# A change to a kernel

A Trainium2 kernel in raw Bass for eight cores. Each change is traced through the code before it is run; then its result is given, and at the end why.

## The inputs

From the reference program:

~~~python
kernel_name = 'mk_seq_preln_d1_jaxref_1024_9ae068'
~~~

The reference program's inputs, by name, type and shape, before any split over the cores:

~~~text
L0_attn_hidden_states: float32 [8, 4096, 1024]
L0_attn_W_qkv: float32 [1024, 4096]
L0_attn_W_g: float32 [1024, 2048]
L0_attn_W_proj: float32 [2048, 1024]
L0_attn_decay: float32 [8]
L0_ffn_ln_g: float32 [1024]
L0_ffn_ln_b: float32 [1024]
L0_ffn_bn_g: float32 [1024]
L0_ffn_bn_b: float32 [1024]
L0_ffn_bn_mean: float32 [1024]
L0_ffn_bn_var: float32 [1024]
L0_ffn_Wr: float32 [1024, 8]
L0_ffn_br: float32 [8]
L0_ffn_W_down: float32 [8, 1024, 64]
L0_ffn_b_down: float32 [8, 64]
L0_ffn_W_up: float32 [8, 64, 1024]
L0_ffn_b_up: float32 [8, 1024]
~~~

## The kernel

This version passes the check below. Parts that the changes do not touch are left out, as marked.

~~~python
import contextlib
import numpy as np
import ml_dtypes
import concourse.bass as bass
import concourse.mybir as mybir
from concourse.bass_utils import run_bass_kernel_spmd
F32 = mybir.dt.float32
BF16 = mybir.dt.bfloat16
I32 = mybir.dt.int32
AF = mybir.ActivationFunctionType
ALU = mybir.AluOpType
AX = mybir.AxisListType
T, D, HH = 4096, 1024, 8
NT = T // 128
KF = D // 128
# ... lines 16 to 22 stand in the diff
        if i < NT:
            order += [(nb, i) for nb in range(4)]
        if i >= 2:
            order += [("p0", i - 2), ("p1", i - 2)]
# ... lines 27 to 35 stand in the diff
    d_x = nc.dram_tensor("x", [NT, 128, D], F32, kind="ExternalInput").ap()
    d_w = nc.dram_tensor("wqkvg", [128, NB, KF, 512], F32, kind="ExternalInput").ap()
    d_wp = nc.dram_tensor("wproj", [128, 16, D], F32, kind="ExternalInput").ap()
    d_tabs = nc.dram_tensor("tabs", [NT, 2, 128, 1024], BF16, kind="ExternalInput").ap()
    d_ident = nc.dram_tensor("ident_d", [128, 128], BF16, kind="ExternalInput").ap()
# ... lines 41 to 47 stand in the diff
    w_sb = A("w_sb", [128, NB, KF, 512], BF16)
    wp_sb = A("wp_sb", [128, 16, D], BF16)
    x_sb = [A(f"x{i}", [128, D], F32) for i in range(4)]
    tabq = A("tabq", [128, 1024], BF16)
    tabk = A("tabk", [128, 1024], BF16)
    z_sb = A("z_sb", [128, D], BF16)
    zT = [A(f"zT{i}", [128, D], BF16) for i in range(2)]
# ... lines 55 to 58 left out
    qr = A("qr", [128, 1024], BF16)
    kr = [A(f"kr{i}", [128, 1024], BF16) for i in range(2)]
    qT = A("qT", [128, 1024], BF16)
    kT = A("kT", [128, 1024], BF16)
# ... lines 63 to 65 left out
    ao = aog[:, 0, :]
    ggT = aog[:, 1, :]
# ... lines 68 to 71 left out
    ident = A("ident", [128, 128], BF16)
    tri = A("tri", [128, 128], BF16)
    cst = A("cst", [128, C_N], F32)
# ... lines 75 to 92 left out
    a_t = A("a_t", [128, NT], F32)
    na_t = A("na_t", [128, NT], F32)
# ... lines 95 to 99 left out
    sm = A("sm", [128, 40], F32)
    idx = A("idx", [128, 2], I32)
    gb = A("gb", [64, 2], F32)
    xs2 = ([w_sb[:, t // 2, (t % 2) * 4:(t % 2) * 4 + 4, :].rearrange("p k n -> p (k n)").bitcast(F32)
            for t in range(24)]
           + [wp_sb[:, 2 * (t - 24):2 * (t - 24) + 2, :].rearrange("p k n -> p (k n)").bitcast(F32)
              for t in range(24, 28)]
           + [x_sb[t % 4][:] for t in range(28, 32)])
# ... lines 108 to 116 stand in the diff
    PA = [nc.alloc_psum_tensor(f"PA{i}", [128, 512], F32) for i in range(3)]
    PT = [nc.alloc_psum_tensor(f"PT{i}", [128, 1024], BF16) for i in range(2)]
    PS = nc.alloc_psum_tensor("PS", [128, 512], F32)
    PO = [nc.alloc_psum_tensor(f"PO{i}", [128, 512], F32) for i in range(2)]
    PY = [PA[0], PA[1], PO[0], PO[1]]
    names = ["cst", "ld", "pows", "cset", "mask", "bnr", "cab",
# ... lines 123 to 130 stand in the diff
             "h_mm", "relu", "y_mm", "y_add", "out_st"]
    names += [f"w_in{i}" for i in range(NB)] + [f"wp_in{i}" for i in range(4)]
    names += [f"x_in{i}" for i in range(4)] + [f"xp_out{i}" for i in range(4)]
    names += ["tabq_in", "tabk_in"] + [f"xq_in{t}" for t in range(28)]
    def a_free(n):
        if n < 3:
            return None
        nb, t = A_ORDER[n - 3]
# ... lines 139 to 144 stand in the diff
        S = {n: stack.enter_context(nc.semaphore(n)) for n in names}
        block = stack.enter_context(nc.Block())
        @block.sync
        def _(E):
            E.dma_start(out=x_sb[0][:], in_=d_x[0]).then_inc(S["x_in0"], 16)
            E.dma_start(out=cst[:], in_=d_cst).then_inc(S["cst"], 16)
            E.dma_start(out=ident[:], in_=d_ident).then_inc(S["cst"], 16)
            E.dma_start(out=tri[:], in_=d_tri).then_inc(S["cst"], 16)
# ... lines 153 to 163 left out
            def tr_z(t):
                E.wait_ge(S["z"], t + 1)
                if t >= 2:
                    E.wait_ge(S["a_mm"], A_SEQ[(11, t - 2)] + 1)
                E.dma_start_transpose(out=zT[t % 2][:].rearrange("p (k n) -> p k n", n=128), in_=z_sb[:]
                                      ).then_inc(S[f"zT{t % 2}"], 16)
            def tr_q(t):
                E.wait_ge(S["qr"], t + 1)
                if t > 0:
                    E.wait_ge(S["o_mm"], 4 * t)
                E.dma_start_transpose(out=qT[:].rearrange("p (k n) -> p k n", n=128), in_=qr[:]
                                      ).then_inc(S["qT"], 16)
            def tr_k(t):
                E.wait_ge(S["kr"], t + 1)
                if t > 0:
                    E.wait_ge(S["s_mm"], 2 * t)
                E.dma_start_transpose(out=kT[:].rearrange("p (k n) -> p k n", n=128), in_=kr[t % 2][:]
                                      ).then_inc(S["kT"], 16)
            def tr_g(t, h):
                E.wait_ge(S["gg"], 2 * t + h + 1)
                if t > 0 and h == 0:
# ... lines 185 to 198 stand in the diff
                if i >= 1:
                    tr_g(i - 1, 0)
                    tr_g(i - 1, 1)
                if i >= 2 and i + 2 < NT:
                    load_x(i + 2)
            for t in range(24):
# ... lines 205 to 212 stand in the diff
                E.dma_start(out=xs2[t], in_=d_xp[t]).then_inc(S[f"xq_in{t}"], 16)
            for t in range(NT):
                E.wait_ge(S["y_add"], 2 * t + 2)
                E.dma_start(out=d_out[t], in_=xs2[t]).then_inc(S["out_st"], 16)
            E.wait_ge(S["out_st"], 16 * NT)
        @block.gpsimd
        def _(E):
# ... lines 220 to 223 left out
            def load_wp(j):
                E.wait_ge(S[f"w_in{6 + j}"], 16)
                E.dma_start(out=wp_sb[:, 4 * j:4 * j + 4], in_=d_wp[:, 4 * j:4 * j + 4]
                            ).then_inc(S[f"wp_in{j}"], 16)
            def ln1(t):
                E.wait_ge(S["mv1"], t + 1)
                E.tensor_scalar(r1t[:], mv1[:, 1:2], EPS, None, ALU.add).then_inc(S["r1t"], 1)
# ... lines 231 to 234 left out
            def gn(t):
                E.wait_ge(S["gmv"], t + 1)
                E.tensor_tensor(gve[:], gmv[:, :, 1], e2[:], ALU.add).then_inc(S["gve"], 1)
# ... lines 238 to 241 left out
            def ln2(t):
                E.wait_ge(S["mv2"], t + 1)
                E.tensor_scalar(a2t[:], mv2[:, 1:2], 1.0 + EPS, EPS * EPS, ALU.mult, ALU.add
                                ).then_inc(S["a2t"], 1)
                E.wait_ge(S["a2t"], t + 1)
                E.tensor_tensor(a_t[:, t:t + 1], a2t[:], nhalf[:, 0:1], ALU.pow).then_inc(S["a2r"], 1)
                E.wait_ge(S["a2r"], t + 1)
                E.tensor_scalar(na_t[:, t:t + 1], mv2[:, 0:1], a_t[:, t:t + 1], -1.0, ALU.mult, ALU.mult
# ... lines 250 to 255 left out
            E.wait_ge(S["cst"], 48)
            E.tensor_scalar(ct[:], cst[:, C_BNV:C_BNV + 8], EPS, None, ALU.add).then_inc(S["cset"], 1)
# ... lines 258 to 260 left out
            E.tensor_scalar(e2[:], e2[:], EPS, None, ALU.mult).then_inc(S["cset"], 1)
            E.wait_ge(S["cset"], 3)
            for nb in range(6, NB):
# ... lines 264 to 271 left out
                if i >= 2:
                    ln2(i - 2)
            E.wait_ge(S["idx"], 1)
            E.indirect_dma_start(out=wd_f, out_offset=None, in_=d_wd,
# ... lines 276 to 282 stand in the diff
            def block_qkvg(t, nb):
                n = A_SEQ[(nb, t)]
# ... lines 285 to 291 stand in the diff
                for k in range(KF):
                    mm = E.matmul(PA[n % 3][:], zT[t % 2][:, k * 128:(k + 1) * 128], w_sb[:, nb, k, :],
                                  start=(k == 0), stop=(k == KF - 1))
# ... lines 295 to 301 stand in the diff
                    for j in range(4):
                        E.wait_ge(S[f"wp_in{j}"], 16)
                sem, val = a_free(n)
                E.wait_ge(S[sem], val)
                for vt in range(16):
# ... lines 307 to 324 stand in the diff
                    h = 4 * s + hh
                    mm = E.matmul(PS[:, hh * 128:(hh + 1) * 128], kT[:, h * 128:(h + 1) * 128],
                                  qT[:, h * 128:(h + 1) * 128], start=True, stop=True)
                mm.then_inc(S["s_mm"], 1)
            def outputs(t, p):
                E.wait_ge(S["sT"], 2 * t + p // 2 + 1)
                if p == 0:
                    E.wait_ge(S["a_ev"], NB * t + 8)
                if t > 0:
                    E.wait_ge(S["st"], 4 * t)
                if p >= 2:
                    E.wait_ge(S["ao"], 4 * t + p - 1)
                for hh in range(2):
# ... lines 338 to 340 left out
                    if t > 0:
                        mm = E.matmul(PO[p % 2][:, hh * 256:(hh + 1) * 256], qT[:, h * 128:(h + 1) * 128],
                                      U[:, h * 256:(h + 1) * 256], start=False, stop=True)
                mm.then_inc(S["o_mm"], 1)
            def state(t, p):
                if p < 2:
                    E.wait_ge(S["ao"], 4 * t + 3 + p)
                else:
                    E.wait_ge(S["st"], 4 * t + p - 1)
                for hh in range(2):
                    h = 2 * p + hh
                    mm = E.matmul(PO[p % 2][:, hh * 256:(hh + 1) * 256],
                                  kr[t % 2][:, h * 128:(h + 1) * 128],
# ... lines 354 to 359 stand in the diff
                    if i >= 1:
                        outputs(i - 1, nb)
                if i >= 2:
                    block_proj(i - 2, 0)
                    block_proj(i - 2, 1)
                for nb in range(4, 8):
# ... lines 366 to 373 stand in the diff
                scores(i, 1)
            for p in range(4):
                outputs(NT - 1, p)
            block_proj(NT - 2, 0)
# ... lines 378 to 386 stand in the diff
            E.wait_ge(S["xadd"], 2 * NT)
            for k in range(KF):
# ... lines 389 to 403 stand in the diff
                mm = E.matmul(PA[2][0:64, 32:33], wd_f[:, k * 64:(k + 1) * 64],
                              cst[:, C_LNB + k:C_LNB + k + 1], start=(k == 0), stop=(k == KF - 1))
            mm.then_inc(S["b_mm"], 1)
            def h_mm(g):
                E.wait_ge(S["zt2"], 4 * g + 4)
# ... lines 409 to 413 left out
                for k in range(KF):
                    mm = E.matmul(PS[0:64, :], wd_bf[:, k * 64:(k + 1) * 64], zt2[g % 3][:, k, :],
                                  start=(k == 0), stop=(k == KF - 1))
                mm.then_inc(S["h_mm"], 1)
            def y_mm(t):
                g = t // 4
                if t % 4 == 0:
# ... lines 421 to 427 stand in the diff
                    m = 2 * t + n
# ... lines 429 to 435 stand in the diff
            for t in range(NT):
                if t % 4 == 0 and t > 0 and t // 4 + 1 < 8:
                    h_mm(t // 4 + 1)
                y_mm(t)
                if t + 12 < NT:
                    ty(t + 12)
        @block.vector
        def _(E):
# ... lines 444 to 449 left out
                E.wait_ge(S["bst"], t + 1)
                if t > 0:
                    E.wait_ge(S["r1"], t)
                E.bn_aggr(mv1[:], bst[:].rearrange("p a b -> p (a b)")).then_inc(S["mv1"], 1)
# ... lines 454 to 460 stand in the diff
                sv = src[:].rearrange("p (h two r) -> p h two r", two=2, r=64)
                c4 = tab[:, 0:512].rearrange("p (h r) -> p h r", r=64).unsqueeze(2).broadcast_to([128, 8, 2, 64])
                s4 = tab[:, 512:1024].rearrange("p (h r) -> p h r", r=64).unsqueeze(2).broadcast_to([128, 8, 2, 64])
                t1 = rt1[:].rearrange("p (h two r) -> p h two r", two=2, r=64)
                t2 = rt2[:].rearrange("p (h two r) -> p h two r", two=2, r=64)
                dv = dst[:].rearrange("p (h two r) -> p h two r", two=2, r=64)
                E.tensor_tensor(t1, sv, c4, ALU.mult)
                E.tensor_tensor(t2, sv, s4, ALU.mult).then_inc(S[half], 1)
                E.wait_ge(S[half], t + 1)
                E.tensor_tensor(dv[:, :, 0], t1[:, :, 0], t2[:, :, 1], ALU.subtract)
                E.tensor_tensor(dv[:, :, 1], t1[:, :, 1], t2[:, :, 0], ALU.add).then_inc(S[done], 1)
            def rotq(t):
                E.wait_ge(S["a_ev"], NB * t + 2)
# ... lines 474 to 480 stand in the diff
                E.wait_ge(S["tabk_in"], 16 * (t + 1))
# ... lines 482 to 488 stand in the diff
                if t > 0 and p == 0:
                    E.wait_ge(S["gmv"], t)
                E.bn_stats(gst[:, 2 * p, :], ao[:, p * 512:p * 512 + 256])
                E.bn_stats(gst[:, 2 * p + 1, :], ao[:, p * 512 + 256:p * 512 + 512]).then_inc(S["gst"], 1)
# ... lines 493 to 499 left out
            def gn_apply(t, half):
                E.wait_ge(S["grs"], t + 1)
                for h in range(4 * half, 4 * half + 4):
                    last = E.tensor_scalar(ao[:, h * 256:(h + 1) * 256], ao[:, h * 256:(h + 1) * 256],
                                           gmv[:, h, 0:1], grs[:, h:h + 1], ALU.subtract, ALU.mult)
                last.then_inc(S["gna"], 1)
            def gating(t, half):
                E.wait_ge(S["gna"], 2 * t + half + 1)
                E.wait_ge(S["a_ev"], NB * t + 12)
                s = slice(half * 1024, (half + 1) * 1024)
                E.tensor_tensor(ao[:, s], ao[:, s], gate[:, t % 2, s], ALU.mult).then_inc(S["gg"], 1)
            def x_add(t, h):
                n = A_SEQ[(f"p{h}", t)]
                s = slice(h * 512, (h + 1) * 512)
                E.wait_ge(S["a_mm"], n + 1)
                E.tensor_tensor(x_sb[t % 4][:, s], PA[n % 3][:], x_sb[t % 4][:, s], ALU.add
# ... lines 516 to 526 left out
            def z_sum(t):
# ... lines 528 to 532 left out
                E.scalar_tensor_tensor(zacc[:], x_sb[t % 4][:], a_t[:, t:t + 1], zacc[:],
                                       ALU.mult, ALU.add).then_inc(S["zacc"], 1)
            def state(t, p):
                E.wait_ge(S["kv_mm"], 4 * t + p + 1)
                if t > 0:
                    E.wait_ge(S["st"], 4 * (t - 1) + p + 1)
                for hh in range(2):
# ... lines 540 to 544 left out
                    else:
                        last = E.scalar_tensor_tensor(u, u, dc[:, h:h + 1], kv, ALU.mult, ALU.add)
                last.then_inc(S["st"], 1)
            def masked(t, s):
                E.wait_ge(S["s_mm"], 2 * t + s + 1)
                if t > 0:
                    E.wait_ge(S["o_mm"], 4 * (t - 1) + 2 * s + 2)
                E.tensor_tensor(sT[:, s * 512:(s + 1) * 512], PS[:], mask[:, s * 512:(s + 1) * 512],
                                ALU.mult).then_inc(S["sT"], 1)
# ... lines 554 to 557 left out
            E.wait_ge(S["cst"], 48)
            E.wait_ge(S["pows"], 4)
            for h in range(HH):
                E.tensor_scalar(mask[:, h * 128:(h + 1) * 128], tri[:], ndc[:, h:h + 1], None, ALU.mult
                                ).then_inc(S["mask"], 1)
            E.wait_ge(S["bnr"], 1)
            E.tensor_tensor(cA[:], cA[:], cst[:, C_BNG:C_BNG + 8], ALU.mult).then_inc(S["cab"], 1)
            E.tensor_sub(cB[:], cst[:, C_LNB:C_LNB + 8], cst[:, C_BNM:C_BNM + 8]).then_inc(S["cab"], 1)
            E.wait_ge(S["cab"], 2)
            E.tensor_tensor(cB[:], cB[:], cA[:], ALU.mult).then_inc(S["cab"], 1)
            E.tensor_tensor(cA[:], cA[:], cst[:, C_LNG:C_LNG + 8], ALU.mult).then_inc(S["cab"], 1)
            E.wait_ge(S["cab"], 4)
# ... lines 570 to 575 stand in the diff
                if 1 <= i <= NT:
                    gn_stats(i - 1, 0)
                    gn_stats(i - 1, 1)
                if i < NT:
# ... lines 580 to 582 left out
                    gn_stats(i - 1, 3)
                    gn_aggr(i - 1)
                if i < NT:
                    rotk(i)
# ... lines 587 to 592 stand in the diff
                    gating(NT - 1, 1)
                if i >= 2:
                    x_add(i - 2, 0)
                if 1 <= i < NT:
# ... lines 597 to 609 left out
                    state(i - 1, 2)
                    state(i - 1, 3)
                if i < NT:
                    masked(i, 0)
# ... lines 614 to 637 stand in the diff
            E.wait_ge(S["cab"], 5)
            E.scalar_tensor_tensor(zb[:], PA[2][:, 0:8], sm[:, 0:1], cA[:], ALU.add, ALU.mult
                                   ).then_inc(S["zb0"], 1)
            E.wait_ge(S["zb0"], 1)
            E.tensor_add(zb[:], zb[:], cB[:]).then_inc(S["zb"], 1)
            norm2(9)
            E.wait_ge(S["lg_mm"], 1)
            E.tensor_tensor(sm[:, 8:16], PA[2][:, 16:24], cst[:, C_BR:C_BR + 8], ALU.add
                            ).then_inc(S["lg"], 1)
            E.wait_ge(S["lg"], 1)
            E.reduce_max(sm[:, 1:2], sm[:, 8:16], AX.X).then_inc(S["mx"], 1)
            E.wait_ge(S["mx"], 1)
            E.tensor_scalar(sm[:, 2:3], sm[:, 1:2], -1.0, None, ALU.mult).then_inc(S["nmx"], 1)
            E.wait_ge(S["ex"], 1)
            E.tensor_scalar(sm[:, 24:32], sm[:, 16:24], 1.0, None, ALU.is_ge).then_inc(S["oh"], 1)
            E.wait_ge(S["oh"], 1)
            E.tensor_tensor(sm[:, 32:40], sm[:, 24:32], cst[:, C_EROW:C_EROW + 8], ALU.mult
                            ).then_inc(S["ohm"], 1)
            E.wait_ge(S["ohm"], 1)
# ... lines 657 to 663 stand in the diff
            E.reciprocal(sm[:, 5:6], sm[:, 4:5]).then_inc(S["gbc"], 1)
            norm2(11)
            E.wait_ge(S["wd_in"], 16)
            E.tensor_tensor(wd_bf.rearrange("p (k n) -> p k n", n=64),
                            wd_f.rearrange("p (k n) -> p k n", n=64),
                            cst[:, C_LNG:C_LNG + 8].unsqueeze(2).broadcast_to([128, 8, 64]), ALU.mult
                            ).then_inc(S["wd_bf"], 1)
            E.wait_ge(S["wu_in"], 16)
            E.wait_ge(S["b_mm"], 1)
            E.tensor_tensor(gb[:, 0:1], PA[2][0:64, 32:33], wu_f[0:64, 1024:1025], ALU.add
                            ).then_inc(S["bsum"], 1)
# ... lines 675 to 687 stand in the diff
                E.wait_ge(S["y_mm"], m + 1)
                if n == 0:
# ... lines 690 to 703 stand in the diff
                if nb < 4:
                    if t > 0 and nb % 2 == 0:
                        E.wait_ge(S["qr" if nb == 0 else "kr"], t)
                    dst = (qn if nb < 2 else kn)[:, (nb % 2) * 512:(nb % 2 + 1) * 512]
                    E.activation(dst, PA[n % 3][:], AF.Copy).then_inc(S["a_ev"], 1)
                elif nb < 8:
                    if t >= 2 and nb == 4:
                        E.wait_ge(S["kv_mm"], 4 * (t - 1))
                    h = 2 * (nb - 4)
                    E.activation(v_sb[:, t % 2, h * 256:(h + 1) * 256], PA[n % 3][:, 0:256], AF.Copy,
                                 scale=dneg[:, h:h + 1])
                    E.activation(v_sb[:, t % 2, (h + 1) * 256:(h + 2) * 256], PA[n % 3][:, 256:512],
                                 AF.Copy, scale=dneg[:, h + 1:h + 2]).then_inc(S["a_ev"], 1)
                else:
                    if t >= 2 and nb == 8:
                        E.wait_ge(S["gg"], 2 * (t - 1))
                    E.activation(gate[:, t % 2, (nb - 8) * 512:(nb - 7) * 512], PA[n % 3][:], AF.Silu
                                 ).then_inc(S["a_ev"], 1)
            def ev_o(t, p):
                E.wait_ge(S["o_mm"], 4 * t + p + 1)
                if t > 0 and p == 0:
                    E.wait_ge(S["ggT0"], 16 * t)
                    E.wait_ge(S["ggT1"], 16 * t)
                E.activation(ao[:, p * 512:(p + 1) * 512], PO[p % 2][:], AF.Copy).then_inc(S["ao"], 1)
            E.wait_ge(S["cst"], 48)
            E.activation(ld[:], cst[:, C_DEC:C_DEC + 8], AF.Ln).then_inc(S["ld"], 1)
            E.wait_ge(S["ld"], 1)
            E.activation(dneg[:], ld[:], AF.Exp, scale=cst[:, C_J:C_J + 1]).then_inc(S["pows"], 1)
            E.activation(e2[:], ld[:], AF.Exp, scale=cst[:, C_J2:C_J2 + 1]).then_inc(S["pows"], 1)
# ... lines 733 to 738 stand in the diff
                    if i >= 1:
# ... lines 740 to 747 stand in the diff
                if t < 28:
                    E.wait_ge(S[f"xq_in{t}"], 16)
                E.wait_ge(S["a2"], t + 1)
# ... lines 751 to 757 stand in the diff
            def ev_y(t):
                g = t // 4
                E.wait_ge(S["ty_mm"], t + 1)
                if t % 4 == 0:
                    if g == 0:
                        E.wait_ge(S["o_mm"], 4 * NT)
                        E.wait_ge(S["kv_mm"], 4 * (NT - 1))
                    elif g == 1:
                        E.wait_ge(S["gg"], 2 * NT)
                    elif g == 2:
                        E.wait_ge(S["a_mm"], A_SEQ[("p1", NT - 1)] + 1)
# ... lines 769 to 775 stand in the diff
                if g == 0:
                    E.wait_ge(S["gb"], 1)
                    E.wait_ge(S["o_mm"], 4 * NT)
                if g >= 2:
                    E.wait_ge(S["y_mm"], 8 * (g - 1))
# ... lines 781 to 812 stand in the diff
    return nc
def _host_constants():
    bf = ml_dtypes.bfloat16
    QK_DIM, SCALE_BASE = 1024, 512.0
    dim_half = QK_DIM // 2
    base_scale = ((np.arange(0, QK_DIM, 2) + 0.4 * QK_DIM) / (1.4 * QK_DIM)).astype(np.float64)
    pos = np.arange(T, dtype=np.float64)
    scale = (base_scale[None, :] ** (pos[:, None] / SCALE_BASE))
    inv_freq = 1.0 / 10000.0 ** (np.arange(dim_half) / dim_half)
    sinus = pos[:, None] * inv_freq[None, :]
    sin, cos = np.sin(sinus), np.cos(sinus)
    dkinv = (QK_DIM // HH) ** -0.5
    tabs = np.concatenate([cos * scale * dkinv, sin * scale * dkinv,
                           cos / scale, sin / scale], axis=1).astype(np.float32).astype(bf)
    ident = np.eye(128, dtype=np.float32).astype(bf)
    tri = np.triu(np.ones((128, 128), np.float32)).astype(bf)
    return tabs, ident, tri
_QKPERM = None
def _qk_perm():
    global _QKPERM
    if _QKPERM is None:
# ... lines 834 to 837 left out
        _QKPERM = np.asarray(perm)
    return _QKPERM
def _col8(v):
    return np.ascontiguousarray(np.asarray(v, np.float32).reshape(8, 128).T)
def kernel(L0_attn_hidden_states, L0_attn_W_qkv, L0_attn_W_g, L0_attn_W_proj,
           L0_attn_decay, L0_ffn_ln_g, L0_ffn_ln_b, L0_ffn_bn_g, L0_ffn_bn_b,
           L0_ffn_bn_mean, L0_ffn_bn_var, L0_ffn_Wr, L0_ffn_br, L0_ffn_W_down,
           L0_ffn_b_down, L0_ffn_W_up, L0_ffn_b_up):
    x = np.asarray(L0_attn_hidden_states, np.float32)
    Wqkv = np.asarray(L0_attn_W_qkv, np.float32)
    Wg = np.asarray(L0_attn_W_g, np.float32)
    Wproj = np.asarray(L0_attn_W_proj, np.float32)
    perm = _qk_perm()
    w = np.concatenate([Wqkv[:, 0:1024][:, perm], Wqkv[:, 1024:2048][:, perm], Wqkv[:, 2048:4096], Wg],
                       axis=1)
    wqkvg = np.ascontiguousarray(w.reshape(KF, 128, NB, 512).transpose(1, 2, 0, 3))
    wproj = np.ascontiguousarray(Wproj.reshape(16, 128, D).transpose(1, 0, 2))
    tabs, ident, tri = _host_constants()
    tabs = np.ascontiguousarray(tabs.reshape(NT, 128, 2, 1024).transpose(0, 2, 1, 3))
    Wr = np.asarray(L0_ffn_Wr, np.float32)
    p = np.arange(128, dtype=np.float32)
    cst = np.zeros((128, C_N), np.float32)
    cst[:, C_DEC:C_DEC + 8] = np.asarray(L0_attn_decay, np.float32).reshape(1, 8)
    cst[:, C_J] = -p
    cst[:, C_J2] = -2.0 * (p + 128.0)
    cst[:, C_LNG:C_LNG + 8] = _col8(L0_ffn_ln_g)
    cst[:, C_LNB:C_LNB + 8] = _col8(L0_ffn_ln_b)
    cst[:, C_BNM:C_BNM + 8] = _col8(L0_ffn_bn_mean)
    cst[:, C_BNV:C_BNV + 8] = _col8(L0_ffn_bn_var)
    cst[:, C_BNG:C_BNG + 8] = _col8(L0_ffn_bn_g)
    cst[:, C_BNB:C_BNB + 8] = _col8(L0_ffn_bn_b)
    cst[:, C_BR:C_BR + 8] = np.asarray(L0_ffn_br, np.float32).reshape(1, 8)
# ... lines 870 to 884 stand in the diff
        in_maps.append({
            "x": np.ascontiguousarray(x[b].reshape(NT, 128, D)), "wqkvg": wqkvg, "wproj": wproj,
            "tabs": tabs, "ident_d": ident, "tri_d": tri, "cst_d": cst, "wd_d": wd, "wu_d": wu,
        })
    res = run_bass_kernel_spmd(nc, in_maps, core_ids=list(range(8)))
    out = np.empty((8, T, D), np.float32)
    for b in range(8):
        out[b] = np.asarray(res.results[b]["out"], np.float32).reshape(T, D)
    return out
~~~

## The check

Each version is built for the chip and then run in the instruction-level simulator with its race detector on. The run must end, and the outputs must be finite and agree with the reference within bounds. A version can fail by a data race, a semaphore race, a deadlock, NaN or inf, wrong values, a read of memory that it has not written, or a refusal by the build. The simulator fills memory that was never written with NaN and refuses most reads of bytes that still belong to an earlier tile.

## Change 1, to the kernel above

~~~diff
--- before.py
+++ after.py
@@ -16,7 +16,7 @@
 NB = 12
 EPS = 1e-5
 C_DEC, C_J, C_J2, C_LNG, C_LNB, C_BNM, C_BNV, C_BNG, C_BNB = 0, 8, 9, 10, 18, 26, 34, 42, 50
-C_BR, C_WR, C_EROW, C_P128, C_P97, C_N = 58, 66, 130, 138, 139, 140
+C_BR, C_WR, C_EROW, C_P128, C_P66, C_M, C_N = 58, 66, 130, 138, 139, 140, 141
 def a_order():
     order = []
     for i in range(NT + 2):
@@ -27,9 +27,23 @@
         if i < NT:
             order += [(nb, i) for nb in range(4, NB)]
     return order
+PZ, PQK = 2, 1
+def t_order():
+    order = [("z", 0)]
+    for i in range(max(PZ - 1, PQK)):
+        if i + 1 < PZ:
+            order.append(("z", i + 1))
+        if i < PQK:
+            order += [("q", i), ("k", i)]
+    order += [("y", t) for t in range(4)]
+    order += [("g0", NT - 1), ("g1", NT - 1)]
+    order += [("y", t) for t in range(4, NT)]
+    return order
 A_ORDER = a_order()
 A_SEQ = {what: n for n, what in enumerate(A_ORDER)}
-Z2_DVE = [t for t in range(4, NT) if t % 2]
+T_ORDER = t_order()
+T_SEQ = {what: n for n, what in enumerate(T_ORDER)}
+Z2_DVE = [5, 7, 9, 11] + [t for t in range(12, NT) if t % 2]
 Z2_ACT = [t for t in range(NT) if t not in Z2_DVE]
 def build_nc():
     nc = bass.Bass("TRN2", target_bir_lowering=False, dynamic_dma_scratch_size=8192)
@@ -41,7 +55,7 @@
     d_tri = nc.dram_tensor("tri_d", [128, 128], BF16, kind="ExternalInput").ap()
     d_cst = nc.dram_tensor("cst_d", [128, C_N], F32, kind="ExternalInput").ap()
     d_wd = nc.dram_tensor("wd_d", [8 * 128, 512], F32, kind="ExternalInput").ap()
-    d_wu = nc.dram_tensor("wu_d", [8 * 97, 1025], F32, kind="ExternalInput").ap()
+    d_wu = nc.dram_tensor("wu_d", [8 * 66, 1025], F32, kind="ExternalInput").ap()
     d_xp = nc.dram_tensor("xp", [NT, 128, D], F32, kind="Internal").ap()
     d_out = nc.dram_tensor("out", [NT, 128, D], F32, kind="ExternalOutput").ap()
     A = nc.alloc_sbuf_tensor
@@ -108,9 +122,9 @@
     z2 = [z_sb, qn, kn, rt1, rt2, qr]
     zt2 = [r[:].rearrange("p two n -> p (two n)").rearrange("p (k n) -> p k n", n=512)
            for r in (v_sb, gate, aog)]
-    hT = [qT[0:97, 0:512], qT[0:97, 512:1024]]
+    hT = [qT[0:66, 0:512], qT[0:66, 512:1024]]
     wd_f = wp_sb[:, 8, :].bitcast(F32)
-    wu_f = wp_sb[:, 9:12, :].rearrange("p k n -> p (k n)").bitcast(F32)[0:97, 0:1025]
+    wu_f = wp_sb[:, 9:12, :].rearrange("p k n -> p (k n)").bitcast(F32)[0:66, 0:1025]
     wd_bf = wp_sb[:, 12, 0:512]
     wu_bf = wp_sb[:, 13, :]
     bu_h = wp_sb[:, 14, :]
@@ -123,8 +137,8 @@
              "bst", "mv1", "r1t", "r1", "z", "rot1q", "qr", "rot1k", "kr",
              "gst", "gmv", "gve", "grs", "gna", "gg", "xadd", "b2t", "mv2", "a2t", "a2r", "a2",
              "zacc0", "zacc", "st", "sT",
-             "a_mm", "ty_mm", "s_mm", "o_mm", "kv_mm",
-             "a_ev", "zT0", "zT1", "qT", "kT", "ggT0", "ggT1", "ao",
+             "a_mm", "tz_mm", "tq_mm", "tk_mm", "tg_mm", "ty_mm", "s_mm", "o_mm", "kv_mm",
+             "a_ev", "zT0", "zT1", "qT", "kT", "zTe", "qTe", "kTe", "ggTe", "ggT0", "ggT1", "ao",
              "z2a", "z2d", "zt2", "nsum", "zs_mm", "c8", "zb0", "zb", "lg_mm", "lg", "mx", "nmx",
              "ex", "sum", "gbc", "oh", "ohm", "imax", "idx", "wd_in", "wu_in", "wd_bf", "wu_bf",
              "buh", "bum", "b_mm", "bsum", "gb", "hones",
@@ -139,6 +153,20 @@
         if nb in ("p0", "p1"):
             return "xadd", 2 * t + (nb == "p1") + 1
         return "a_ev", NB * t + nb + 1
+    def t_free(n):
+        if n < 2:
+            return None
+        kind, t = T_ORDER[n - 2]
+        return {"z": ("zTe", t + 1), "q": ("qTe", t + 1), "k": ("kTe", t + 1), "g0": ("ggTe", 1),
+                "g1": ("ggTe", 2), "y": ("zt2", t + 1)}[kind]
+    def zT_done(t):
+        if t < PZ:
+            return "zTe", t + 1
+        return f"zT{t % 2}", 16 * len(range(PZ + (t - PZ) % 2, t + 1, 2))
+    def qT_done(t):
+        return ("qTe", t + 1) if t < PQK else ("qT", 16 * (t - PQK + 1))
+    def kT_done(t):
+        return ("kTe", t + 1) if t < PQK else ("kT", 16 * (t - PQK + 1))
     def z2_done(t):
         return ("z2d", Z2_DVE.index(t) + 1) if t in Z2_DVE else ("z2a", Z2_ACT.index(t) + 1)
     with contextlib.ExitStack() as stack:
@@ -185,14 +213,20 @@
                     E.wait_ge(S["a_mm"], A_SEQ[("p1", t - 1)] + 1)
                 E.dma_start_transpose(out=ggT[:, h * 1024:(h + 1) * 1024].rearrange("p (k n) -> p k n", n=128),
                                       in_=ao[:, h * 1024:(h + 1) * 1024]).then_inc(S[f"ggT{h}"], 16)
-            tr_z(0)
             for i in range(NT):
-                tr_q(i)
+                if i >= PQK:
+                    tr_q(i)
+                else:
+                    E.wait_ge(S["qr"], i + 1)
                 if i + 1 < NT:
                     E.dma_start(out=tabq[:], in_=d_tabs[i + 1, 0]).then_inc(S["tabq_in"], 16)
-                tr_k(i)
+                if i >= PQK:
+                    tr_k(i)
+                else:
+                    E.wait_ge(S["kr"], i + 1)
                 if i + 1 < NT:
                     E.dma_start(out=tabk[:], in_=d_tabs[i + 1, 1]).then_inc(S["tabk_in"], 16)
+                if PZ <= i + 1 < NT:
                     tr_z(i + 1)
                 if i >= 2 and i - 2 < 28:
                     store_xp(i - 2)
@@ -205,8 +239,6 @@
                 E.wait_ge(S["a_mm"], A_SEQ[(t // 2, NT - 1)] + 1)
                 E.wait_ge(S[f"xp_out{t % 4}"], 16 * (t // 4 + 1))
                 E.dma_start(out=xs2[t], in_=d_xp[t]).then_inc(S[f"xq_in{t}"], 16)
-            tr_g(NT - 1, 0)
-            tr_g(NT - 1, 1)
             for t in range(24, 28):
                 E.wait_ge(S["a_mm"], A_SEQ[("p1", NT - 1)] + 1)
                 E.wait_ge(S[f"xp_out{t % 4}"], 16 * (t // 4 + 1))
@@ -276,7 +308,7 @@
                                  in_offset=bass.IndirectOffsetOnAxis(ap=idx[:, 0:1], axis=0)
                                  ).then_inc(S["wd_in"], 16)
             E.indirect_dma_start(out=wu_f, out_offset=None, in_=d_wu,
-                                 in_offset=bass.IndirectOffsetOnAxis(ap=idx[0:97, 1:2], axis=0)
+                                 in_offset=bass.IndirectOffsetOnAxis(ap=idx[0:66, 1:2], axis=0)
                                  ).then_inc(S["wu_in"], 16)
         @block.tensor
         def _(E):
@@ -285,7 +317,8 @@
                 if t == 0:
                     E.wait_ge(S[f"w_in{nb}"], 16)
                 if nb == 0:
-                    E.wait_ge(S[f"zT{t % 2}"], 16 * (t // 2 + 1))
+                    sem, val = zT_done(t)
+                    E.wait_ge(S[sem], val)
                 if a_free(n):
                     sem, val = a_free(n)
                     E.wait_ge(S[sem], val)
@@ -295,7 +328,9 @@
                 mm.then_inc(S["a_mm"], 1)
             def block_proj(t, h):
                 n = A_SEQ[(f"p{h}", t)]
-                if h == 0:
+                if h == 0 and t == NT - 1:
+                    E.wait_ge(S["ggTe"], 2)
+                elif h == 0:
                     E.wait_ge(S["ggT0"], 16 * (t + 1))
                     E.wait_ge(S["ggT1"], 16 * (t + 1))
                 if t == 0 and h == 0:
@@ -307,18 +342,36 @@
                     mm = E.matmul(PA[n % 3][:], ggT[:, vt * 128:(vt + 1) * 128],
                                   wp_sb[:, vt, h * 512:(h + 1) * 512], start=(vt == 0), stop=(vt == 15))
                 mm.then_inc(S["a_mm"], 1)
+            def transposes(kind, t, src, done):
+                n = T_SEQ[(kind, t)]
+                if t_free(n):
+                    sem, val = t_free(n)
+                    E.wait_ge(S[sem], val)
+                for k in range(8):
+                    tr = E.transpose(PT[n % 2][:, k * 128:(k + 1) * 128], src[:, k * 128:(k + 1) * 128],
+                                     ident[:])
+                tr.then_inc(S[done], 1)
+            def tz(t):
+                E.wait_ge(S["z"], t + 1)
+                transposes("z", t, z_sb, "tz_mm")
+            def tq(t):
+                E.wait_ge(S["qr"], t + 1)
+                transposes("q", t, qr, "tq_mm")
+            def tk(t):
+                E.wait_ge(S["kr"], t + 1)
+                transposes("k", t, kr[t % 2], "tk_mm")
+            def tg(t, h):
+                E.wait_ge(S["gg"], 2 * t + h + 1)
+                transposes(f"g{h}", t, ao[:, h * 1024:(h + 1) * 1024], "tg_mm")
             def ty(t):
                 sem, val = z2_done(t)
                 E.wait_ge(S[sem], val)
-                if t >= 2:
-                    E.wait_ge(S["zt2"], t - 1)
-                for k in range(8):
-                    tr = E.transpose(PT[t % 2][:, k * 128:(k + 1) * 128],
-                                     z2[t % 6][:, k * 128:(k + 1) * 128], ident[:])
-                tr.then_inc(S["ty_mm"], 1)
+                transposes("y", t, z2[t % 6], "ty_mm")
             def scores(t, s):
-                E.wait_ge(S["qT"], 16 * (t + 1))
-                E.wait_ge(S["kT"], 16 * (t + 1))
+                sem, val = qT_done(t)
+                E.wait_ge(S[sem], val)
+                sem, val = kT_done(t)
+                E.wait_ge(S[sem], val)
                 if t + s > 0:
                     E.wait_ge(S["sT"], 2 * t + s)
                 for hh in range(4):
@@ -354,6 +407,7 @@
                                   v_sb[:, t % 2, h * 256:(h + 1) * 256], start=True, stop=True)
                 mm.then_inc(S["kv_mm"], 1)
             E.wait_ge(S["cst"], 48)
+            tz(0)
             for i in range(NT):
                 for nb in range(4):
                     block_qkvg(i, nb)
@@ -366,8 +420,14 @@
                     block_qkvg(i, nb)
                     if i >= 1:
                         state(i - 1, nb - 4)
+                if i + 1 < PZ:
+                    tz(i + 1)
                 block_qkvg(i, 8)
+                if i < PQK:
+                    tq(i)
                 block_qkvg(i, 9)
+                if i < PQK:
+                    tk(i)
                 block_qkvg(i, 10)
                 scores(i, 0)
                 block_qkvg(i, 11)
@@ -378,9 +438,11 @@
             block_proj(NT - 2, 1)
             for t in range(4):
                 ty(t)
+            tg(NT - 1, 0)
+            tg(NT - 1, 1)
             block_proj(NT - 1, 0)
             block_proj(NT - 1, 1)
-            for t in range(4, 8):
+            for t in range(4, 6):
                 ty(t)
             E.wait_ge(S["zacc"], NT)
             E.wait_ge(S["nsum"], 1)
@@ -389,15 +451,14 @@
                 E.matmul(PA[2][:, k:k + 1], zacc[:, k * 128:(k + 1) * 128], ones[:, 0:1],
                          start=True, stop=True)
             E.matmul(PA[2][:, 8:9], ones[:], nsum[:, 0:1], start=True, stop=True).then_inc(S["zs_mm"], 1)
-            ty(8)
+            ty(6)
             E.wait_ge(S["zb"], 1)
             for k in range(KF):
                 mm = E.matmul(PA[2][:, 16:24], zb[:, k:k + 1].broadcast_to([128, 128]),
                               cst[:, C_WR + k * 8:C_WR + (k + 1) * 8], start=(k == 0), stop=(k == KF - 1))
             mm.then_inc(S["lg_mm"], 1)
-            ty(9)
-            ty(10)
-            ty(11)
+            for t in range(7, 12):
+                ty(t)
             E.wait_ge(S["wd_in"], 16)
             E.wait_ge(S["lg"], 1)
             for k in range(KF):
@@ -421,7 +482,8 @@
                     E.wait_ge(S["relu"], g + 1)
                 if t == 0:
                     E.wait_ge(S["bum"], 1)
-                    E.wait_ge(S["hones"], 2)
+                    E.wait_ge(S["wu_bf"], 1)
+                    E.wait_ge(S["hones"], 1)
                     E.wait_ge(S["ao"], 4 * NT)
                     E.wait_ge(S["st"], 4 * (NT - 1))
                 for n in range(2):
@@ -429,7 +491,7 @@
                     if m >= 4:
                         E.wait_ge(S["y_add"], m - 3)
                     E.matmul(PY[m % 4][:], hT[g % 2][:, (t % 4) * 128:(t % 4 + 1) * 128],
-                             wu_bf[0:97, n * 512:(n + 1) * 512], start=True, stop=True
+                             wu_bf[0:66, n * 512:(n + 1) * 512], start=True, stop=True
                              ).then_inc(S["y_mm"], 1)
             h_mm(0)
             h_mm(1)
@@ -454,7 +516,8 @@
             def ln1_apply(t):
                 E.wait_ge(S["r1"], t + 1)
                 if t > 0:
-                    E.wait_ge(S[f"zT{(t - 1) % 2}"], 16 * ((t - 1) // 2 + 1))
+                    sem, val = ("tz_mm", t) if t - 1 < PZ else zT_done(t - 1)
+                    E.wait_ge(S[sem], val)
                 E.tensor_scalar(z_sb[:], x_sb[t % 4][:], mv1[:, 0:1], r1[:, 0:1], ALU.subtract, ALU.mult
                                 ).then_inc(S["z"], 1)
             def rot(t, src, tab, dst, half, done):
@@ -474,7 +537,8 @@
                 E.wait_ge(S["tabq_in"], 16 * (t + 1))
                 if t > 0:
                     E.wait_ge(S["kr"], t)
-                    E.wait_ge(S["qT"], 16 * t)
+                    sem, val = ("tq_mm", t) if t - 1 < PQK else qT_done(t - 1)
+                    E.wait_ge(S[sem], val)
                 rot(t, qn, tabq, qr, "rot1q", "qr")
             def rotk(t):
                 E.wait_ge(S["a_ev"], NB * t + 4)
@@ -482,7 +546,8 @@
                 E.wait_ge(S["qr"], t + 1)
                 if t >= 2:
                     E.wait_ge(S["kv_mm"], 4 * (t - 1))
-                    E.wait_ge(S["kT"], 16 * (t - 1))
+                    sem, val = ("tk_mm", t - 1) if t - 2 < PQK else kT_done(t - 2)
+                    E.wait_ge(S[sem], val)
                 rot(t, kn, tabk, kr[t % 2], "rot1k", "kr")
             def gn_stats(t, p):
                 E.wait_ge(S["ao"], 4 * t + p + 1)
@@ -570,6 +635,16 @@
             E.tensor_add(cB[:], cB[:], cst[:, C_BNB:C_BNB + 8])
             E.tensor_scalar(cA[:], cA[:], 1.0 / T, None, ALU.mult).then_inc(S["cab"], 1)
             E.wait_ge(S["mask"], 8)
+            def norm2(t):
+                if t < 28:
+                    E.wait_ge(S[f"xq_in{t}"], 16)
+                if t >= 6:
+                    E.wait_ge(S["ty_mm"], t - 5)
+                else:
+                    sem, val = qT_done(NT - 1)
+                    E.wait_ge(S[sem], val)
+                E.tensor_scalar(z2[t % 6][:], xs2[t], a_t[:, t:t + 1], na_t[:, t:t + 1],
+                                ALU.mult, ALU.add).then_inc(S["z2d"], 1)
             def iteration(i):
                 if i + 1 < NT:
                     ln1_stats(i + 1)
@@ -587,6 +662,7 @@
                 if i + 1 < NT:
                     ln1_apply(i + 1)
                 if i == NT:
+                    norm2(5)
                     gn_apply(NT - 1, 0)
                     gating(NT - 1, 0)
                     gn_apply(NT - 1, 1)
@@ -614,24 +690,11 @@
                     masked(i, 1)
             for i in range(NT + 2):
                 iteration(i)
-            def norm2(t):
-                if t < 28:
-                    E.wait_ge(S[f"xq_in{t}"], 16)
-                if t >= 6:
-                    E.wait_ge(S["ty_mm"], t - 5)
-                else:
-                    E.wait_ge(S["qT"], 16 * NT)
-                E.tensor_scalar(z2[t % 6][:], xs2[t], a_t[:, t:t + 1], na_t[:, t:t + 1],
-                                ALU.mult, ALU.add).then_inc(S["z2d"], 1)
             E.wait_ge(S["a2"], NT)
             E.reduce_sum(nsum[:, 0:1], na_t[:], AX.X).then_inc(S["nsum"], 1)
-            norm2(5)
             norm2(7)
             E.wait_ge(S["o_mm"], 4 * NT)
-            E.memset(qT[64:97, :], 0.0).then_inc(S["hones"], 1)
-            E.wait_ge(S["hones"], 1)
-            E.memset(qT[64:65, :], 1.0)
-            E.memset(qT[96:97, :], 1.0).then_inc(S["hones"], 1)
+            E.memset(qT[64:66, :], 1.0).then_inc(S["hones"], 1)
             E.wait_ge(S["zs_mm"], 1)
             E.tensor_copy(sm[:, 0:1], PA[2][:, 8:9]).then_inc(S["c8"], 1)
             E.wait_ge(S["c8"], 1)
@@ -657,7 +720,7 @@
             E.reduce_max(sm[:, 3:4], sm[:, 32:40], AX.X).then_inc(S["imax"], 1)
             E.wait_ge(S["imax"], 1)
             E.tensor_scalar(idx[:, 0:1], sm[:, 3:4], -128.0, cst[:, C_P128:C_P128 + 1], ALU.mult, ALU.add)
-            E.tensor_scalar(idx[:, 1:2], sm[:, 3:4], -97.0, cst[:, C_P97:C_P97 + 1], ALU.mult, ALU.add
+            E.tensor_scalar(idx[:, 1:2], sm[:, 3:4], -66.0, cst[:, C_P66:C_P66 + 1], ALU.mult, ALU.add
                             ).then_inc(S["idx"], 1)
             E.reduce_sum(sm[:, 4:5], sm[:, 16:24], AX.X).then_inc(S["sum"], 1)
             E.wait_ge(S["sum"], 1)
@@ -675,13 +738,11 @@
             E.wait_ge(S["bsum"], 1)
             E.wait_ge(S["gbc"], 1)
             E.tensor_scalar(gb[:, 1:2], gb[:, 0:1], sm[0:64, 5:6], None, ALU.mult).then_inc(S["gb"], 1)
-            E.wait_ge(S["wu_bf"], 1)
-            E.tensor_scalar(bu_h[96:97, :], wu_f[96:97, 0:1024], sm[96:97, 5:6], None, ALU.mult
-                            ).then_inc(S["buh"], 1)
-            E.tensor_scalar(wu_bf[64:65, :], wu_f[64:65, 0:1024], sm[64:65, 5:6], None, ALU.mult)
+            E.tensor_scalar(bu_h[64:66, :], wu_f[64:66, 0:1024], sm[64:66, 5:6], cst[64:66, C_M:C_M + 1],
+                            ALU.mult, ALU.mult).then_inc(S["buh"], 1)
             E.wait_ge(S["buh"], 1)
-            E.scalar_tensor_tensor(wu_bf[96:97, :], wu_f[96:97, 0:1024], sm[96:97, 5:6], bu_h[96:97, :],
-                                   ALU.mult, ALU.subtract).then_inc(S["bum"], 1)
+            E.scalar_tensor_tensor(wu_bf[64:66, :], wu_f[64:66, 0:1024], sm[64:66, 5:6], bu_h[64:66, :],
+                                   ALU.mult, ALU.add).then_inc(S["bum"], 1)
             def y_add(t, n):
                 m = 2 * t + n
                 s = slice(n * 512, (n + 1) * 512)
@@ -690,14 +751,30 @@
                     sem, val = z2_done(t)
                     E.wait_ge(S[sem], val)
                 E.tensor_tensor(xs2[t][:, s], PY[m % 4][:], xs2[t][:, s], ALU.add).then_inc(S["y_add"], 1)
-            for g in range(8):
-                for t in range(4 * g, 4 * g + 4):
-                    y_add(t, 0)
-                    y_add(t, 1)
-                    if t + 12 in Z2_DVE:
-                        norm2(t + 12)
+            norm2(13)
+            norm2(15)
+            for t in range(NT):
+                y_add(t, 0)
+                y_add(t, 1)
+                if t + 16 in Z2_DVE:
+                    norm2(t + 16)
         @block.scalar
         def _(E):
+            def ev_zT(t):
+                E.wait_ge(S["tz_mm"], t + 1)
+                E.activation(zT[t % 2][:], PT[T_SEQ[("z", t)] % 2][:], AF.Copy).then_inc(S["zTe"], 1)
+            def ev_qT(t):
+                E.wait_ge(S["tq_mm"], t + 1)
+                E.activation(qT[:], PT[T_SEQ[("q", t)] % 2][:], AF.Copy).then_inc(S["qTe"], 1)
+            def ev_kT(t):
+                E.wait_ge(S["tk_mm"], t + 1)
+                E.activation(kT[:], PT[T_SEQ[("k", t)] % 2][:], AF.Copy).then_inc(S["kTe"], 1)
+            def ev_g(h):
+                E.wait_ge(S["tg_mm"], h + 1)
+                if h == 0:
+                    E.wait_ge(S["a_mm"], A_SEQ[("p1", NT - 2)] + 1)
+                E.activation(ggT[:, h * 1024:(h + 1) * 1024], PT[T_SEQ[(f"g{h}", NT - 1)] % 2][:], AF.Copy
+                             ).then_inc(S["ggTe"], 1)
             def ev_block(t, nb):
                 n = A_SEQ[(nb, t)]
                 E.wait_ge(S["a_mm"], n + 1)
@@ -733,6 +810,7 @@
             E.activation(dc[:], ld[:], AF.Exp, scale=128.0).then_inc(S["pows"], 1)
             E.activation(ndc[:], ld[:], AF.Exp, scale=-128.0).then_inc(S["pows"], 1)
             E.wait_ge(S["pows"], 4)
+            ev_zT(0)
             for i in range(NT):
                 for nb in range(4):
                     ev_block(i, nb)
@@ -740,8 +818,16 @@
                         ev_o(i - 1, nb)
                 for nb in range(4, 8):
                     ev_block(i, nb)
-                for nb in range(8, NB):
-                    ev_block(i, nb)
+                if i + 1 < PZ:
+                    ev_zT(i + 1)
+                ev_block(i, 8)
+                if i < PQK:
+                    ev_qT(i)
+                ev_block(i, 9)
+                if i < PQK:
+                    ev_kT(i)
+                ev_block(i, 10)
+                ev_block(i, 11)
             for p in range(4):
                 ev_o(NT - 1, p)
             def norm2(t):
@@ -751,7 +837,8 @@
                 if t >= 6:
                     E.wait_ge(S["ty_mm"], t - 5)
                 elif t == 0:
-                    E.wait_ge(S[f"zT{(NT - 1) % 2}"], 16 * (NT // 2))
+                    sem, val = zT_done(NT - 1)
+                    E.wait_ge(S[sem], val)
                     E.wait_ge(S["kr"], NT)
                 E.activation(z2[t % 6][:], xs2[t], AF.Identity, scale=a_t[:, t:t + 1],
                              bias=na_t[:, t:t + 1]).then_inc(S["z2a"], 1)
@@ -769,7 +856,7 @@
                     else:
                         E.wait_ge(S["h_mm"], g - 2)
                 E.activation(zt2[g % 3][:, :, (t % 4) * 128:(t % 4 + 1) * 128],
-                             PT[t % 2][:].rearrange("p (k n) -> p k n", n=128), AF.Copy
+                             PT[T_SEQ[("y", t)] % 2][:].rearrange("p (k n) -> p k n", n=128), AF.Copy
                              ).then_inc(S["zt2"], 1)
             def relu(g):
                 E.wait_ge(S["h_mm"], g + 1)
@@ -781,32 +868,36 @@
                 E.activation(hT[g % 2][0:64, :], PS[0:64, :], AF.Relu, bias=gb[:, 1:2],
                              scale=sm[0:64, 5:6]).then_inc(S["relu"], 1)
             E.activation(ld[:, 0:1], dc[:, 0:1], AF.Exp)
-            for t in range(3):
+            for t in range(4):
                 norm2(t)
-            ev_y(0)
-            norm2(3)
-            for t in range(1, 4):
+            for t in range(4):
                 ev_y(t)
+            ev_g(0)
+            ev_g(1)
             norm2(4)
             norm2(6)
-            for t in range(4, 8):
-                ev_y(t)
             norm2(8)
-            ev_y(8)
+            ev_y(4)
             norm2(10)
+            ev_y(5)
+            ev_y(6)
             E.wait_ge(S["nmx"], 1)
             E.activation(sm[:, 16:24], sm[:, 8:16], AF.Exp, bias=sm[:, 2:3]).then_inc(S["ex"], 1)
+            ev_y(7)
+            ev_y(8)
             for t in range(9, 12):
                 ev_y(t)
             E.wait_ge(S["wu_in"], 16)
-            E.activation(wu_bf[0:97, :], wu_f[:, 0:1024], AF.Copy).then_inc(S["wu_bf"], 1)
+            E.activation(wu_bf[0:64, :], wu_f[0:64, 0:1024], AF.Copy).then_inc(S["wu_bf"], 1)
             relu(0)
+            norm2(12)
+            norm2(14)
             relu(1)
             for t in range(12, NT):
                 if t % 4 == 0 and t > 12:
                     relu(t // 4 - 2)
-                if t in Z2_ACT:
-                    norm2(t)
+                if t + 4 in Z2_ACT:
+                    norm2(t + 4)
                 ev_y(t)
             relu(6)
             relu(7)
@@ -870,15 +961,15 @@
     cst[:, C_WR:C_WR + 64] = Wr.reshape(8, 128, 8).transpose(1, 0, 2).reshape(128, 64)
     cst[:, C_EROW:C_EROW + 8] = 8.0 - np.arange(8, dtype=np.float32)
     cst[:, C_P128] = 8 * 128 + p
-    cst[:, C_P97] = 8 * 97 + p
+    cst[:, C_P66] = 8 * 66 + p
     Wd = np.asarray(L0_ffn_W_down, np.float32)
     wd = np.ascontiguousarray(Wd.reshape(8, 8, 128, 64).transpose(0, 2, 1, 3).reshape(1024, 512))
-    wu = np.zeros((8, 97, 1025), np.float32)
+    wu = np.zeros((8, 66, 1025), np.float32)
     wu[:, 0:64, 0:1024] = np.asarray(L0_ffn_W_up, np.float32)
-    wu[:, 64, 0:1024] = np.asarray(L0_ffn_b_up, np.float32)
-    wu[:, 96, 0:1024] = np.asarray(L0_ffn_b_up, np.float32)
+    wu[:, 64:66, 0:1024] = np.asarray(L0_ffn_b_up, np.float32)[:, None, :]
+    cst[65, C_M] = -1.0
     wu[:, 0:64, 1024] = np.asarray(L0_ffn_b_down, np.float32)
-    wu = np.ascontiguousarray(wu.reshape(8 * 97, 1025))
+    wu = np.ascontiguousarray(wu.reshape(8 * 66, 1025))
     nc = build_nc()
     in_maps = []
     for b in range(8):
~~~

### Trace

1. Hunks, in order.
   - Constants: `C_P66`, `C_M`, `C_N`=141. `PZ=2`, `PQK=1`, `T_ORDER`, and a rewritten `Z2_DVE`.
   - The expert table goes from 97 to 66 rows: `d_wu`, `hT`, `wu_f`, the gather, `wu_bf`, `bu_h`, and the ones rows of `qT`.
   - New semaphores: `tz_mm`, `tq_mm`, `tk_mm`, `tg_mm`, `zTe`, `qTe`, `kTe`, `ggTe`. Helpers `t_free`, `zT_done`, `qT_done`, `kT_done`.
   - Sync queue: DMA transposes of z0, z1, q0, k0 and of both halves of g31 are dropped.
   - TensorE: those tiles are transposed into `PT`, and the `ty` order changes.
   - ScalarE: `ev_zT`, `ev_qT`, `ev_kT`, `ev_g`, with `norm2`/`ev_y` reordered.
   - VectorE: changed waits, `norm2(5)` inside iteration NT, two `norm2` calls ahead of the `y_add` loop, new bias arithmetic.
   - Host: `wu` and `cst` contents.

2. T_ORDER by hand: z0=0, z1=1, q0=2, k0=3, y0..y3=4..7, g0=8, g1=9, y4=10, and y_t=t+6 after that. Code order on TensorE is `tz(0)`, then in i=0 `tz(1)` after block 7, `tq(0)` after block 8, `tk(0)` after block 9; at the end `ty` 0..3, `tg` twice, `ty` 4,5,6,7..11, 12 up. The two agree, so `PT[n % 2]` alternates.

3. Is a `PT` bank rewritten before it is read? `t_free`: q0 waits `zTe`>=1, k0 `zTe`>=2, y0 `qTe`>=1, y1 `kTe`>=1, y2 `zt2`>=1, g0 `zt2`>=3, g1 `zt2`>=4, y4 `ggTe`>=1, y5 `ggTe`>=2, y6 `zt2`>=5. Each names the ScalarE read of the same bank two transposes back. Each `PT` is 1024 bf16 = 2 KiB, one bank; the transposes write 2-byte contiguous even runs, which the Trainium skill's PSUM page gives as landing at their own addresses. The two engines are never in one bank together.

4. Counts of `zT`. DMAs now begin at t=2. `zT_done(2)` is zT0 at 16·len(range(2,3,2))=16, the first DMA on zT0. `zT_done(3)` is zT1, 16. `zT_done(31)` is zT1, 16·15=240, with odd t 3..31 giving 15 DMAs. `ln1_apply(1)` and (2) wait `tz_mm` 1 and 2 before overwriting `z_sb`; `ln1_apply(3)` waits zT0 16. `tr_z(2)` waits a_mm of (11,0), which follows `ev_zT(0)` through block 0's wait `zTe`>=1. All exact.

5. Counts of `qT`, `kT`. `tr_q(1)` is the first DMA and `qT_done(1)`=16; `qT_done(31)`=496, 31 DMAs. `rotq(1)` waits `tq_mm`>=1; `rotq(2)` waits 16. `rotk(2)` waits `tk_mm`>=1 before rewriting `kr[0]`; `rotk(3)` waits 16. `tr_q(1)` still waits `o_mm`>=4 and `tr_k(1)` `s_mm`>=2, both behind `scores(0)`, which waits `qTe` and `kTe`. Removing `tr_q(0)` would also remove the wait protecting `tabq`; the `else` branches keep `qr` and `kr` waits before each table load. Closed.

6. Can iteration 0 deadlock? `tz(1)` needs `z`>=2. VectorE reaches `ln1_apply(1)` after `rotk(0)`, needing `a_ev`>=4, and `tz_mm`>=1. ScalarE evacuates blocks 0..7 before `ev_zT(1)`. Block 8 needs the evacuation of block 5, already earlier. `tq(0)` and `tk(0)` need only `qr`, `kr`. No cycle.

7. Tail for g31. `tg` waits `gg` 63 and 64, from `gating(NT - 1, ..)` in VectorE iteration 32. `ev_g(0)` waits a_mm of (p1,30), the last reader of the old `ggT`; `block_proj(31,0)` waits `ggTe`>=2. Other proj blocks wait ggT0/ggT1 up to 16·31, matching the 31 remaining DMAs; `ev_o(31,0)` waits 496 too. `ao` is overwritten by `ev_y(8)` only behind a_mm (p1,31), after `tg`.

8. `norm2(5)` moved into iteration 32. Does it wait on something behind VectorE itself? It needs `xq_in5`: the Sync queue gets there after `tr_g(30,..)`, whose `gg` comes from iteration 31, and waits a_mm (2,31). Nothing depends on iteration 32. It writes `qr` behind `qT_done(31)`. It now stands before `E.wait_ge(S["a2"], NT)`, so who orders its read of `a_t`, `na_t` column 5? `z_sum` of earlier tiles already reads `a_t` on this engine, and rewriting `mv2` requires the gpsimd reader of it to be finished; those waits are in lines left out. Column 5 is 25-odd tiles old by then. Nothing printed shows it open.

9. Tail progress. ScalarE: `norm2` 0..3 need no `ty_mm`; `ev_y` 0..3; `ev_g`; `norm2` 4, 6 (`ty_mm`>=1), 8 (>=3); `ev_y(4)`; `norm2(10)` (>=5); `ev_y` 5, 6; `nmx`. TensorE: ty0..3, tg, proj 31 (needs `xadd` 61, iteration 32), ty4, ty5, sums, ty6, `lg_mm`. ty8 needs `zt2`>=7, given by `ev_y(6)` before `nmx`. ty9 needs `zt2`>=8 after the exponent, whose `nmx` needs `lg_mm` and stands behind `norm2(9)` (`xq_in9`, `ty_mm`>=4). ty11 needs `norm2(11)`, which VectorE issues before waiting `b_mm`. It drains.

10. Steady tail. Is the `norm2` order the same as the index order in `z2_done`? `Z2_DVE` is 5,7,...,31: issued 5,7,9,11,13,15, then t+16 for t=1..15. `Z2_ACT` is 0..4,6,8,...: issued 0..3,4,6,8,10,12,14, then t+4 for t=12..26. Both match. `norm2(17)` at t=1 waits `ty_mm`>=12, met by ty11. `norm2(19)` at t=3 waits >=14, ty13 after `y_mm(1)`. On ScalarE `norm2(16)` waits >=11 and `norm2(20)` at t=16 >=15, ty14 after `y_mm(2)`. `relu(2)` waits `h_mm(2)`, issued before `y_mm(4)`. No cycle.

11. The 66-row form. `idx` = -66(8-e)+528+p = 66e+p. Rows 64 and 65 both hold `b_up`. `C_M` is 0 at row 64, -1 at 65: `bu_h` is 0 and -bf16(b·s); `wu_bf` row 64 is bf16(b·s), row 65 the remainder. Summed with ones rows this is b·s. VectorE operands all start at partition 64, and both pointer scalars are fp32, so they share one dtype, as the Trainium skill's VectorE page requires. ScalarE writes rows 0..63, VectorE 64..65; `y_mm(0)` waits `wu_bf`, `bum`, `hones`>=1. The memset covers both ones rows behind `o_mm` 128.

12. The riskiest access is `norm2(5)` ahead of the `a2` wait, closed only by earlier ordering in unprinted lines; next is the `PT` reuse, closed by `t_free`. All printed counts match. The forecast is that the version passes.

Verdict before the run: it passes the check (chance of passing: 86 in 100).

### Result

The version passed the check. It also gave the right result on a Trainium2 chip.

## Why change 1 passed

A near version deadlocked:

~~~text
DeadlockException: Deadlock detected!
simulate(): machine quiescent with 5 timeline(s) still parked — deadlock:
  Core 0: DVE waits for ACT, ACT waits for PE, PE waits for DVE.
  Core 0: DVE is stuck at I-8381 (EventSemaphore, just before kernel.py:526): a_ev (Sem141) is 0 and must be >= 2. ACT I-11915 (Activation, kernel.py:781) would add 1, but comes 3 instructions after I-11912, where ACT is stuck; 383 more instructions would add to it.
  Core 0: ACT is stuck at I-11912 (EventSemaphore, just before kernel.py:761): tz_mm (Sem133) is 1 and must be >= 2. PE I-1410 (Matmult, kernel.py:348) would add 1, but comes 8 instructions after I-1402, where PE is stuck.
[cut]
~~~

From that version to this one:

~~~diff
--- before.py
+++ after.py
@@ -30,7 +30,10 @@
 PZ, PQK = 2, 1
 def t_order():
-    order = [("z", t) for t in range(PZ)]
-    for t in range(PQK):
-        order += [("q", t), ("k", t)]
+    order = [("z", 0)]
+    for i in range(max(PZ - 1, PQK)):
+        if i + 1 < PZ:
+            order.append(("z", i + 1))
+        if i < PQK:
+            order += [("q", i), ("k", i)]
     order += [("y", t) for t in range(4)]
     order += [("g0", NT - 1), ("g1", NT - 1)]
@@ -405,6 +408,5 @@
                 mm.then_inc(S["kv_mm"], 1)
             E.wait_ge(S["cst"], 48)
-            for t in range(PZ):
-                tz(t)
+            tz(0)
             for i in range(NT):
                 for nb in range(4):
@@ -419,4 +421,6 @@
                     if i >= 1:
                         state(i - 1, nb - 4)
+                if i + 1 < PZ:
+                    tz(i + 1)
                 block_qkvg(i, 8)
                 if i < PQK:
@@ -807,6 +811,5 @@
             E.activation(ndc[:], ld[:], AF.Exp, scale=-128.0).then_inc(S["pows"], 1)
             E.wait_ge(S["pows"], 4)
-            for t in range(PZ):
-                ev_zT(t)
+            ev_zT(0)
             for i in range(NT):
                 for nb in range(4):
@@ -816,4 +819,6 @@
                 for nb in range(4, 8):
                     ev_block(i, nb)
+                if i + 1 < PZ:
+                    ev_zT(i + 1)
                 ev_block(i, 8)
                 if i < PQK:
~~~

The place most likely to break is the start-up of tile 1. `tz(1)` waits `z`>=2, and VectorE raises that only in `ln1_apply(1)`, which follows `rotq(0)` (`a_ev`>=2) and `rotk(0)` (`a_ev`>=4). So TensorE and ScalarE must pass blocks 0 to 3 before either waits for tile 1. Here `if i + 1 < PZ: tz(i + 1)` stands after block 7, and `ev_zT(i + 1)` stands after `ev_block(i, 7)`, when `a_ev` can already reach 8.

The near version ran both calls before the main loop: `for t in range(PZ): tz(t)` and `for t in range(PZ): ev_zT(t)`. Its message shows the resulting cycle. VectorE is stuck with `a_ev` at 0 where it needs 2. ScalarE is stuck at `tz_mm` 1 where it needs 2, with its first `a_ev` increment 3 instructions after that point. TensorE is stuck before the matmult that would raise `tz_mm`. The message as printed is cut before it names TensorE's semaphore, but its first `Core 0` line says that TensorE waits for VectorE. By the code the wait is `z`>=2: it is the only wait in `tz(1)`, since `t_free(1)` is None, and the eighth transpose after it raises `tz_mm`.

The rule comes from the code and the message: each queue stops at its first unmet wait, so increments placed behind it do not come until that wait is met, and in a cycle it never is. The `t_order` edit gives the same list for `PZ, PQK = 2, 1`.

The trace in hindsight. Step 6 decided it: it put `a_ev`>=4 before `ln1_apply(1)` and blocks 0 to 7 before `ev_zT(1)`; the second is the ScalarE half of the order the near version lacked, the other half being blocks 0 to 7 before `tz(1)` on TensorE. One clause of step 6 is false as written: `tq(0)` and `tk(0)` do not need only `qr` and `kr`, since `t_free` also makes them wait `zTe`>=1 and `zTe`>=2, as step 3 lists. Those counts come from `ev_zT(0)` and `ev_zT(1)`, which ScalarE reaches without either transpose, so the conclusion of no cycle stands. The recounted values hold: 240 on `zT1`, 496 on `qT` and on `ggT0`, `xadd` 61, and index 66e+p.

Step 8 rested partly on left-out lines for the ordering of `a_t` and `na_t` column 5, and step 12 called that access the riskiest. The pass settles the doubt for the checker: no race was reported there. The start-up order was the sharper risk.

To carry over. When a tile's transpose moves from a DMA queue onto TensorE with a ScalarE copy, trace what its producer engine must wait for first, and check that neither queue reaches the new wait before issuing the increments that producer needs.
